# A change to a kernel

A Trainium2 kernel in Tile. Each change is traced through the code before it is run; then its result is given, and at the end why.

## The inputs

From the reference program:

~~~python
kernel_name = 'mk_gnn_resnorm_d4_gnn_r16_8f65f5'
~~~

The reference program's inputs, by name, type and shape:

~~~text
x: float32 [6250, 256]
src: int32 [106250]
dst: int32 [106250]
edge_type_16: int32 [106250]
edge_type_32: int32 [106250]
edge_weight1: float32 [106250, 1]
L0_gnn_W_l: float32 [256, 256]
L0_gnn_b_l: float32 [256]
L0_gnn_W_r: float32 [256, 256]
L0_gnn_gamma: float32 [256]
L0_gnn_beta: float32 [256]
L1_gnn_relvectors: float32 [16, 256]
L1_gnn_w_ih: float32 [768, 256]
L1_gnn_w_hh: float32 [768, 256]
L1_gnn_b_ih: float32 [768]
L1_gnn_b_hh: float32 [768]
L2_gnn_bases: float32 [8, 256, 256]
L2_gnn_w_comp: float32 [32, 8]
L3_gnn_W_qkv: float32 [256, 768]
L3_gnn_W_o: float32 [256, 256]
L3_gnn_ln1_g: float32 [256]
L3_gnn_ln1_b: float32 [256]
L3_gnn_W_i: float32 [256, 1024]
L3_gnn_W_out2: float32 [1024, 256]
L3_gnn_ln2_g: float32 [256]
L3_gnn_ln2_b: float32 [256]
~~~

## The kernel

This version passes the check below. Parts that the changes do not touch are left out, as marked.

~~~python
from contextlib import ExitStack
import numpy as np
import concourse.bass as bass
import concourse.tile as tile
from concourse import mybir
from concourse._compat import with_exitstack
F32 = mybir.dt.float32
F32R = mybir.dt.float32r
BF16 = mybir.dt.bfloat16
I32 = mybir.dt.int32
AF = mybir.ActivationFunctionType
ALU = mybir.AluOpType
# ... lines 13 to 16 left out
PSUM = bass.MemoryType.PSUM
DRAM = bass.MemoryType.DRAM
N, D, E = 6250, 256, 106250
NP = N + 128
K = 16
LB = 43
STEP = 128 * K - LB
G = -(-E // STEP)
# ... lines 25 to 29 left out
WD = WQ + LB + 128
NBAD = 10
# ... lines 32 to 34 left out
    return bass.AP(tensor=ap.tensor, offset=ap.offset, ap=[[0, p]] + [list(s) for s in ap.ap[1:]])
class _Gnn:
    def __init__(self, ctx, tc, a):
        self.ctx, self.tc, self.nc, self.a = ctx, tc, tc.nc, a
    def setup(self):
        nc, a = self.nc, self.a
        cp = self.cp = self.ctx.enter_context(self.tc.tile_pool(name="const", bufs=1))
        dp = self.ctx.enter_context(self.tc.tile_pool(name="dram", bufs=1, space=DRAM))
# ... lines 43 to 45 left out
        self.xq = dp.tile([NP, 4 * D], F32, name="xq")
        self.lanes = dp.tile([G, 4, 128], F32, name="lanes")
        self.pick = dp.tile([G * 4, 128, 2, 4, 128], BF16, name="pick")
# ... lines 49 to 57 left out
        self.slot = ep.tile([128, G, K], I32, name="slot")
# ... lines 59 to 67 left out
        self.ident = cp.tile([128, 128], F32, name="ident")
# ... lines 69 to 72 left out
        raw = cp.tile([128, G + 1], F32, name="raw")
# ... lines 74 to 80 left out
        with self.tc.tile_pool(name="setup", bufs=1) as sp:
# ... lines 82 to 86 left out
        self.w1 = xs.enter_context(self.tc.tile_pool(name="w1", bufs=1))
# ... lines 88 to 125 left out
        st = pool.tile([128, 6], F32, name="st")[0:n]
        nc.vector.bn_stats(st, y)
        mv = pool.tile([128, 2], F32, name="mv")[0:n]
# ... lines 129 to 142 left out
    def layer0(self, background):
# ... lines 144 to 146 left out
        with ExitStack() as ctx:
# ... lines 148 to 179 left out
                        S = sp.tile([128, 128], F32, name="S")
# ... lines 181 to 193 left out
                            pv = ps.tile([128, 2], F32, name="po")
                        S = sp.tile([128, 128], F32, name="S")
# ... lines 196 to 208 left out
                pt = ps.tile([128, 2, 128], F32, name="pt")
# ... lines 210 to 213 left out
                po = ps.tile([128, D], F32, name="po")
# ... lines 215 to 227 left out
                on = wk.tile([128, D], F32, name="on", bufs=2)
                nc.scalar.activation(on, ob, AF.Copy, scale=ss)
                pu = ps.tile([128, 2, 128], F32, name="pt")
# ... lines 231 to 244 left out
            with tc.tile_pool(name="ownp", bufs=1) as op:
# ... lines 246 to 255 left out
            A, B = (self.w1.tile([128, 2], F32, name=n) for n in "AB")
# ... lines 257 to 275 left out
        pt = ps.tile([128, 2, 128], F32, name="pt")[0:G, 0]
# ... lines 277 to 280 left out
    def close_up(self, pp):
# ... lines 282 to 284 left out
        with self.tc.tile_pool(name="close", bufs=1, side="right") as sp:
            for t in range(2):
                n = 4 * min(GB, G - GB * t)
                tile_ = lambda name, dt=I32, w=WD: sp.tile([4 * GB, w], dt, name=name)[0:n]
                def load(name, dt=I32, w=WD + 2):
                    v = tile_(name, dt, w)
                    nc.sync.dma_start(v, a[name][t, 0:n])
                    return v
# ... lines 293 to 306 left out
                sh, n1, m, P = tile_("sh"), tile_("n1", F32, WD + 1), tile_("m"), tile_("P")
# ... lines 308 to 325 left out
                W, A = src[:, 0:WD].bitcast(F32), sh
# ... lines 327 to 340 left out
                P = P[:, 0:WQ]
                def turned(out, v, add=None):
                    pt = pp.tile([128, 4, 128], F32, name="pt")[:, :, 0:n]
# ... lines 344 to 384 left out
        mv = pool.tile([128, 2, 2], F32, name="mvb")
# ... lines 386 to 397 left out
    def activate(self):
        nc, tc, a = self.nc, self.tc, self.a
        A, B = self.AB
# ... lines 401 to 404 left out
        with ExitStack() as ctx:
            pool = lambda n, b, **k: ctx.enter_context(tc.tile_pool(name=n, bufs=b, **k))
            wk, sm, ps = pool("l0k2", 3, reuse_waits="tile"), pool("l0m2", 6), pool("l0p2", 4, space=PSUM)
            ctx.enter_context(tc.manual_schedule(engines=ORDERED))
            xs, rT, pt, mv, hl, yn = self.residuals, {}, {}, {}, {}, {}
            def relu(q):
                rT[q] = wk.tile([128, 2, B3, 128], F32, name="rT")
                for h in range(2):
                    nc.scalar.activation(rT[q][:, h, 0:size(q)], outT[:, q * B3:q * B3 + size(q), h], AF.Relu,
                                         bias=B[:, h:h + 1], scale=A[:, h:h + 1])
# ... lines 415 to 421 left out
            def stats(q):
                mv[q] = sm.tile([128, B3, 2], F32, name="mvs")
                st = sm.tile([128, B3, 6], F32, name="st")
# ... lines 425 to 428 left out
            def root(q):
                nc.scalar.activation(mv[q][:, 0:size(q), 1], mv[q][:, 0:size(q), 1], AF.Sqrt, bias=self.eps(1e-5))
            def shift(q):
                n = size(q)
                nc.vector.reciprocal(mv[q][:, 0:n, 1], mv[q][:, 0:n, 1])
                nc.vector.scalar_tensor_tensor(mv[q][:, 0:n, 0], mv[q][:, 0:n, 0], -1.0, mv[q][:, 0:n, 1], ALU.mult, ALU.mult)
            def norm(q):
                n = size(q)
                nc.scalar.activation(yn[q][:, 0], pt[q][0][:, 0], AF.Identity,
                                     bias=mv[q][:, 0, 0:1], scale=mv[q][:, 0, 1:2])
# ... lines 439 to 443 left out
            def high(q):
                n = size(q)
                hl[q] = wk.tile([128, B3, 2, D], F32R, name="hl")
# ... lines 447 to 459 left out
    def weights1(self, ps):
        nc, tc, a = self.nc, self.tc, self.a
        wp = self.w1
# ... lines 463 to 469 left out
        with tc.tile_pool(name="l1b", bufs=1) as sp:
# ... lines 471 to 477 left out
            for c in range(3):
                pr = ps.tile([128, D], F32, name="po")[0:16]
# ... lines 480 to 488 left out
    def layer1(self):
        nc, tc, a = self.nc, self.tc, self.a
        load = self.weights2()
        with ExitStack() as ctx:
            pool = lambda n, b, **k: ctx.enter_context(tc.tile_pool(name=n, bufs=b, **k))
            wp, ps = pool("l1w", 1), pool("l1p", 1, space=PSUM)
# ... lines 495 to 501 left out
            sp, wk, sm, gp = pool("l1s", 24), pool("l1k", 2), pool("l1m", 4), pool("l1g", 20)
            ctx.enter_context(tc.manual_schedule(engines=ORDERED))
            chunks = [(g, j) for g in range(G) for j in range(OWN)]
            AHEAD = 10
            o, ready = {}, {}
            def fetch(g, j):
# ... lines 508 to 513 left out
                S = sp.tile([128, 128], F32R, name="S")
# ... lines 515 to 518 left out
            def add(g, j):
# ... lines 520 to 522 left out
                t, S, Sb = ready.pop((g, j))
# ... lines 524 to 531 left out
            def rows(g):
                nr = self.node0(g)
                hl = hls[g] = wk.tile([128, 2, D], F32, name="hl", bufs=3)
# ... lines 535 to 540 left out
            def gru(g):
# ... lines 542 to 550 left out
                pt = ps.tile([128, 4, 128], F32, name="pt")
# ... lines 552 to 589 left out
                st = sm.tile([128, 6], F32, name="st6")
                nc.vector.bn_stats(st, y)
                mv = sm.tile([128, 2], F32, name="mv")
# ... lines 593 to 602 left out
            load = load(wk)
# ... lines 604 to 620 left out
    def weights2(self):
        nc, tc, a = self.nc, self.tc, self.a
        st = self.stack2 = ExitStack()
        wp = st.enter_context(tc.tile_pool(name="w2", bufs=1, side="right"))
# ... lines 625 to 629 left out
        def load(pool):
            for b in range(8):
                self.split(pool, bases[:, :, b], a["bases"][b].rearrange("(h p) o -> p h o", p=128))
                yield
            for c in range(0, 3 * D, D):
                self.split(pool, Wqkv[:, :, :, c:c + D], a["Wqkv"].rearrange("(h p) o -> p h o", p=128)[:, :, c:c + D])
                yield
            nc.sync.dma_start(b2, _bc(a["ln2"][1:2]))
            wc = pool.tile([96, 8], F32, name="wc")
            for i in range(3):
                nc.sync.dma_start(wc[32 * i:32 * i + 32], a["wcomp"])
            for i in range(3):
                part = slice(32 * i, 32 * i + 32)
                nc.vector.tensor_copy(wc3[part], wc[part])
                for _ in range(i):
                    nc.vector.tensor_tensor(wc[part], wc[part], wc3[part], ALU.subtract)
                    nc.vector.tensor_copy(wc3[part], wc[part])
            yield
        return load
    def split(self, pool, out, src):
        nc = self.nc
        raw = pool.tile([128, 2, D], F32, name="raw", bufs=1)
        nc.sync.dma_start(raw, src)
        nc.scalar.copy(out[:, 0], raw)
        nc.vector.tensor_tensor(out[:, 1], raw, out[:, 0].bitcast(F32), ALU.subtract)
    def windows(self, pp):
# ... lines 656 to 658 left out
        with self.tc.tile_pool(name="winp", bufs=1) as sp:
# ... lines 660 to 663 left out
                pt = pp.tile([128, 4, 128], F32, name="pt").rearrange("p a b -> p (a b)")[:, 0:(g1 - g0) * K]
# ... lines 665 to 670 left out
    def slots(self, pp):
        nc = self.nc
        with self.tc.tile_pool(name="slotp", bufs=1, side="right") as sp:
# ... lines 674 to 677 left out
            ps = [pp.tile([128, 4, 128], F32, name="pt").rearrange("p a b -> p (a b)")[:, 0:n] for _ in range(2)]
# ... lines 679 to 693 left out
    def layer2(self):
        nc, tc, a = self.nc, self.tc, self.a
        load = self.weights3()
        with ExitStack() as ctx:
            pool = lambda n, b, **k: ctx.enter_context(tc.tile_pool(name=n, bufs=b, **k))
            wp, wk, sm = pool("l2w", 1), pool("l2k", 2), pool("l2m", 4)
            gp = pool("l2g", 13)
# ... lines 701 to 713 left out
            def at(step, rank, f, *args):
                plan.setdefault(step, []).append((rank, f, args))
            class Group:
# ... lines 717 to 774 left out
                def spread(o, i):
# ... lines 776 to 816 left out
                def combine(o, q):
                    if q == 0:
                        o.po = ps.tile([128, D], F32, name="po")
# ... lines 820 to 822 left out
                def stats(o, i):
                    if i == 0:
                        o.y = wk.tile([128, D], F32, name="y")
                        nc.vector.scalar_tensor_tensor(o.y, o.po, 0.0, o.x, ALU.max, ALU.add)
                        o.st = sm.tile([128, 6], F32, name="st")
                        nc.vector.bn_stats(o.st, o.y)
                    elif i == 1:
                        o.mv = sm.tile([128, 2], F32, name="mv")
# ... lines 831 to 833 left out
                def norm(o):
# ... lines 835 to 837 left out
                    o.xq = wk.tile([128, 4, D], F32, name="xq")
                    nc.scalar.activation(o.xq[:, 0], o.y, AF.Identity, bias=mv[:, 0:1], scale=mv[:, 1:2])
                def turn(o):
                    o.pt = ps.tile([128, 2, 128], F32, name="pt")
# ... lines 842 to 854 left out
                def query(o, i):
                    if i == 0:
                        o.pq = ps.tile([128, D], F32, name="pt")
# ... lines 858 to 871 left out
            small = [(h, i, j) for i, j in ((0, 0), (0, 1), (1, 0)) for h in range(2)]
            groups = [Group(g) for g in range(G)]
            for i in range(8):
                at(OWN * (4 + i) + 11, 9, next, load, None)
# ... lines 876 to 878 left out
    def sort(self):
        nc, tc, a = self.nc, self.tc, self.a
        W = NSORT // 128
        with ExitStack() as ctx:
            pp = ctx.enter_context(tc.tile_pool(name="sortp", bufs=2, space=PSUM))
# ... lines 884 to 888 left out
            sp = ctx.enter_context(tc.tile_pool(name="sort", bufs=1, side="right"))
# ... lines 890 to 895 left out
            pi = sp.tile([128, 1], I32, name="pi")
            nc.gpsimd.iota(pi, pattern=[[0, 1]], base=0, channel_multiplier=1)
            bit = sp.tile([128, 7], I32, name="bit")
            for m in range(7):
                nc.vector.tensor_scalar(bit[:, m:m + 1], pi, m, 1, ALU.logical_shift_right, ALU.bitwise_and)
# ... lines 901 to 916 left out
            def transpose():
                for q in range(W // 512):
                    pt = pp.tile([128, 4, 128], F32, name="pt")
                    for i in range(4):
                        nc.tensor.transpose(pt[:, i], buf[cur][:, (4 * q + i) * 128:(4 * q + i + 1) * 128], self.ident)
                    nc.scalar.copy(buf[1 - cur][:, q * 512:(q + 1) * 512], pt.rearrange("p a b -> p (a b)"))
            for k in range(1, 18):
# ... lines 924 to 926 left out
                elif k < 10:
# ... lines 928 to 930 left out
                elif k == 10:
# ... lines 932 to 962 left out
    def by_source(self, buf, pp):
# ... lines 964 to 971 left out
        at = lambda off, ap: bass.AP(tensor=keys.tensor, offset=keys.offset + off, ap=ap)
        with tc.tile_pool(name="bysrc", bufs=1) as sp:
# ... lines 974 to 976 left out
            nk = sp.tile([128, G], I32, name="nk")
            nc.sync.dma_start(nk, at(LB, [[0, 128], [STEP, G]]))
# ... lines 979 to 986 left out
            nc.vector.tensor_scalar(nk, nk, 13, 0x1FFF, ALU.logical_shift_right, ALU.bitwise_and)
            n3 = self.n3 = cp.tile([128, G + 1], F32, name="n3")
            nc.vector.tensor_copy(n3[:, 0:G], nk)
# ... lines 990 to 993 left out
            nc.vector.tensor_tensor(rel, ef, n3[:, 0:G, None].to_broadcast([128, G, K]), ALU.subtract)
# ... lines 995 to 1004 left out
            for i, j in ((0, 0), (1, K - 1)):
                col = sp.tile([128, G], F32, name=f"col{i}")
                nc.vector.tensor_copy(col, rel[:, :, j])
                pt = pp.tile([128, 4, 128], F32, name="pt")[0:G, 0]
                nc.tensor.transpose(pt, col, self.ident)
                nc.scalar.copy(ft[:, i], pt)
# ... lines 1011 to 1027 left out
    def pickers(self, g, ps, wk):
        nc = self.nc
        sts = []
        for q in range(6):
            for i in range(4):
                c = 4 * q + i
                if c < K:
                    if i == 0:
                        sts.append(wk.tile([128, 2, 4, 128], BF16, name="st", bufs=6))
# ... lines 1037 to 1040 left out
            if q > 1:
                st, n4 = sts[q - 2], min(4, K - 4 * (q - 2))
                pS = ps.tile([128, 4, 128], BF16, name="pS")
                for i in range(n4):
                    nc.tensor.transpose(pS[:, i], st[:, 0, i], self.identb)
                nc.scalar.copy(st[:, 1, 0:n4], pS[:, 0:n4])
                nc.sync.dma_start(self.pick[g * 4 + q - 2][:, :, 0:n4], st[:, :, 0:n4])
            yield
    def weights3(self):
        nc, tc, a = self.nc, self.tc, self.a
        self.stack3 = ExitStack()
        wp = self.stack3.enter_context(tc.tile_pool(name="l3w", bufs=1))
        def load():
            Wo = wp.tile([128, 2, D], F32, name="Wo")
            nc.sync.dma_start(Wo, a["Wo"].rearrange("(h p) o -> p h o", p=128))
            ln1 = wp.tile([128, 2, 2], F32, name="ln1")
            nc.sync.dma_start(ln1, a["ln1"])
# ... lines 1058 to 1067 stand in the diff
                yield
            steps, carry = [], []
            for i in range(2):
                steps.append(wp.tile([128, 8 * K + 1], F32, name=f"steps{i}"))
# ... lines 1072 to 1091 stand in the diff
            ctx.enter_context(tc.manual_schedule(engines=ORDERED | {mybir.EngineType.Pool}))
            plan = {}
            def at(step, rank, f, *args):
# ... lines 1095 to 1101 stand in the diff
                        at(s + j * 4 // 5 + 33, 3, o.add, j)
                    for q in range(NQ):
                        at(s + 4 * q - 11, 0, o.sources, q)
# ... lines 1105 to 1111 stand in the diff
                        at(s + p + 2, 3, o.multiply, p)
                    at(s + 14, 6, o.limits)
                    at(s + 19, 1, o.scan)
                    at(s + 21, 1, o.up)
                    at(s + 23, 1, o.across)
                    at(s + 25, 6, o.back)
                    at(s + 27, 1, o.weigh)
# ... lines 1119 to 1122 left out
                    at(s + 52, 4, o.project)
                    left = G - 1 - g
                    e = s + K * left
                    last = lambda n, *v: e + v[left] if left < len(v) else s + n
                    at(last(54, 53), 0, o.residual)
                    st = last(56, 53)
                    for i in range(2):
# ... lines 1130 to 1159 stand in the diff
                        o.row = nc.values_load(self_.n3i[0:1, g:g + 1], engines=SP, min_val=0, max_val=N,
                                               skip_runtime_bounds_check_because=CHECKED)
                        Q = wk.tile([128, 2, D], F32, name="Q", bufs=2)
                        nc.sync.dma_start(Q.rearrange("p h d -> p (h d)"), self_.xq[bass.ds(o.row, 128), 2 * D:])
                        o.Q = Q.bitcast(F32R)
                        o.s = wk.tile([128, 8, K], F32, name="s", bufs=3)
                    if j % 4 == 0:
# ... lines 1167 to 1176 stand in the diff
                    for j in range(p, min(p + 2, K)):
                        for h in range(2):
                            nc.tensor.matmul(pq[:, j - p], o.ST[j // 4][:, j % 4], o.Q[:, h], start=h == 0, stop=h == 1)
                def multiply(o, p):
                    q, n = p // 4, min(2, K - p)
                    if p % 4 == 0:
                        o.pr[q] = wk.tile([128, 4, D], F32, name="pr")
                    i = p % 4
                    nc.vector.tensor_tensor(o.pr[q][:, i:i + n], o.pq.pop(p)[:, 0:n], o.t[q][:, i:i + n, 0], ALU.mult)
                def reduce(o, q):
                    n = size(q)
                    nc.vector.tensor_reduce(o.s[:, :, 4 * q:4 * q + n].rearrange("p h j -> p j h"),
                                            o.pr.pop(q)[:, 0:n].rearrange("p j (h d) -> p j h d", h=8), AX.X, ALU.add)
                def limits(o):
                    o.ln = wk.tile([8, 4, 128], F32, name="ln")
                    src = self_.lanes[o.g]
                    nc.sync.dma_start(o.ln, bass.AP(tensor=src.tensor, offset=src.offset, ap=[[0, 8], [128, 4], [1, 128]]))
                    nc.scalar.copy(steps[o.g % 2][:, 0:8 * K].rearrange("p (h j) -> p h j", h=8),
                                   self_.step[:, o.g, None, :].to_broadcast([128, 8, K]))
                def scan(o):
                    st, s = steps[o.g % 2], o.s
                    m1 = wk.tile([128, 8, K], F32, name="m1", bufs=1)
                    nc.vector.tensor_tensor_scan(flat(m1), st[:, 0:8 * K], flat(s), -BIG, ALU.add, ALU.max)
                    m = o.m = wk.tile([128, 8, K], F32, name="m")
                    nc.vector.tensor_tensor_scan(flat(m)[:, ::-1], st[:, 1:][:, ::-1], flat(m1)[:, ::-1], -BIG, ALU.add, ALU.max)
                def up(o):
                    pl = o.pl = ps.tile([128, 512], F32, name="pl")
                    nc.tensor.transpose(pl[0:8, 0:128], o.m[:, :, K - 1], self_.ident)
                    nc.tensor.transpose(pl[0:8, 128:256], o.m[:, :, 0], self_.ident)
                def across(o):
                    up = o.pl[0:8, 0:256].rearrange("p (i n) -> p i n", i=2)
                    ca, ln = carry[o.g % 2], o.ln
                    nc.vector.tensor_tensor(ca[:, 0, 1:128], up[:, 0, 0:127], ln[:, 0, 1:128], ALU.add)
                    nc.vector.tensor_tensor(ca[:, 1, 0:127], up[:, 1, 1:128], ln[:, 1, 0:127], ALU.add)
                    co = o.co = wk.tile([8, 2, 128], F32, name="co", bufs=1)
                    nc.vector.tensor_tensor_scan(co[:, 0], ln[:, 2], ca[:, 0], -BIG, ALU.add, ALU.max)
                    nc.vector.tensor_tensor_scan(co[:, 1][:, ::-1], ln[:, 3][:, ::-1], ca[:, 1][:, ::-1], -BIG, ALU.add, ALU.max)
                def back(o):
                    for i in range(2):
                        nc.tensor.transpose(o.pl[:, 256 + 8 * i:264 + 8 * i], o.co[:, i], self_.ident[0:8, 0:8])
                def weigh(o):
# ... lines 1218 to 1224 left out
                    nc.vector.tensor_tensor(s, s, m, ALU.subtract)
                def exp(o):
                    nc.scalar.activation(o.s, o.s, AF.Exp, scale=1.0 / 32.0 ** 0.5)
                    o.weights(0)
                def weights(o, q):
                    n = size(q)
# ... lines 1231 to 1240 stand in the diff
                    if q:
                        o.weights(q)
                    vw = o.vw[q]
                    w = o.s[:, :, 4 * q:4 * q + n].rearrange("p h j -> p j h")
                    e = nc.gpsimd if q == NQ - 1 else nc.vector
                    e.tensor_tensor(vw[:, 0:n, 0:D].rearrange("p j (h d) -> p j h d", h=8),
                                            o.t[q][:, 0:n, 1].rearrange("p j (h d) -> p j h d", h=8),
                                            w[:, :, :, None].to_broadcast([128, n, 8, 32]), ALU.mult)
                def add(o, j):
                    if j == 0:
                        o.pa = ps.tile([128, D + 8], F32, name="pa")
                    nc.tensor.matmul(o.pa, o.S[j // 4][:, j % 4], o.vw[j // 4][:, j % 4], start=j == 0, stop=j == K - 1)
                def divide(o, i):
                    if i == 0:
                        o.x = nk.tile([128, D], F32, name="x")
                        nc.sync.dma_start(o.x, self_.xq[bass.ds(o.row, 128), 0:D])
                        o.dn = sm.tile([128, 8], F32, name="dn")
                        nc.vector.tensor_scalar(o.dn, o.pa[:, D:], 1e-30, None, ALU.max)
                    elif i == 1:
                        nc.vector.reciprocal(o.dn, o.dn)
                    else:
                        o.att = nk.tile([128, D], F32, name="att")
                        nc.vector.tensor_tensor(heads(o.att), heads(o.pa[:, 0:D]), o.dn[:, :, None].to_broadcast([128, 8, 32]), ALU.mult)
                def turn_att(o):
                    pt = ps.tile([128, 2, 128], F32, name="pt")
                    for h in range(2):
                        nc.tensor.transpose(pt[:, h], o.att[:, h * 128:(h + 1) * 128], self_.ident)
                    o.T = nk.tile([128, 2, 128], F32, name="T")
                    nc.scalar.copy(o.T, pt)
                def project(o):
                    o.po = ps.tile([128, D], F32, name="pt")
                    for h in range(2):
                        nc.tensor.matmul(o.po, o.T[:, h], Wo[:, h], start=h == 0, stop=h == 1)
                def residual(o):
                    o.y = nk.tile([128, D], F32, name="y")
                    nc.vector.tensor_tensor(o.y, o.po, o.x, ALU.add)
                def stats(o, i):
                    if i == 0:
                        o.six = sm.tile([128, 6], F32, name="st6")
                        nc.vector.bn_stats(o.six, o.y)
                    else:
                        o.mv = sm.tile([128, 2], F32, name="mv", bufs=8)
                        nc.vector.bn_aggr(o.mv, o.six)
# ... lines 1284 to 1322 stand in the diff
                        nc.vector.scalar_tensor_tensor(v, v, mv[:, 0:1], g2, ALU.subtract, ALU.mult)
                    elif i == 1:
                        nc.vector.reciprocal(mv[:, 1:2], mv[:, 1:2])
                    else:
                        nc.vector.scalar_tensor_tensor(v, v, mv[:, 1:2], o.x, ALU.mult, ALU.add)
                def shift(o, i):
                    if i == 0:
                        return nc.vector.reciprocal(o.mv[:, 1:2], o.mv[:, 1:2])
                    nc.vector.scalar_tensor_tensor(o.mv[:, 0:1], o.mv[:, 0:1], -1.0, o.mv[:, 1:2], ALU.mult, ALU.mult)
# ... lines 1332 to 1337 stand in the diff
                for _, f, args in sorted(plan[step], key=lambda e: e[0]):
                    f(*args)
    def note(self, col, v, op=ALU.max):
        self.nc.vector.tensor_reduce(self.bad[0:v.shape[0], col:col + 1], v, AX.XY if len(v.shape) == 3 else AX.X, ALU.max)
    def check_destinations(self):
        nc, tc = self.nc, self.tc
        W = NSORT // 128
        with tc.tile_pool(name="chk", bufs=1) as sp:
# ... lines 1346 to 1351 left out
            nc.vector.tensor_tensor(t, d[:, 1:], d[:, 0:W], ALU.subtract)
# ... lines 1353 to 1367 left out
    def check_sources(self):
        nc, tc = self.nc, self.tc
        with tc.tile_pool(name="chk3", bufs=1) as sp:
            c = sp.tile([128, G], F32, name="c")
            nc.vector.tensor_tensor(c, self.n3[:, 1:], self.n3[:, 0:G], ALU.subtract)
# ... lines 1373 to 1377 left out
    def verdict(self):
        nc, tc = self.nc, self.tc
        with tc.tile_pool(name="ver", bufs=1) as sp, tc.tile_pool(name="verp", bufs=1, space=PSUM) as pp:
# ... lines 1381 to 1385 left out
            pr = pp.tile([1, NBAD], F32, name="pr")
            nc.tensor.transpose(pr, col, self.ident[0:NBAD, 0:NBAD])
            one = sp.tile([1, 1], F32, name="one")
            nc.vector.tensor_reduce(one, pr, AX.X, ALU.add)
# ... lines 1390 to 1392 left out
    def general(self):
# ... lines 1394 to 1399 left out
        with ExitStack() as ctx:
            pool = lambda n, b, **k: ctx.enter_context(tc.tile_pool(name=n, bufs=b, **k))
            wp, wk, ps = pool("gw", 1), pool("gk", 1), pool("gp", 1, space=PSUM)
# ... lines 1403 to 1408 left out
            idb = wp.tile([128, 128], F32, name="low")
            nc.vector.tensor_tensor(idb, self.iof, self.iop, ALU.is_lt)
            def load(name, src, shape, **k):
                t = wp.tile(shape, F32, name=name)
                nc.sync.dma_start(t, src)
                return t
            def fill(acc, v):
                w = acc.shape[1]
                z = wp.tile([128, w], F32, name=f"fill{w}")
                nc.vector.memset(z, v)
                with tc.For_i(0, TR, 128) as i:
                    nc.sync.dma_start(acc[bass.ds(i, 128), :], z)
            def chunk(i, key):
                e = wk.tile([128, 4], I32, name="e")
                nc.sync.dma_start(e, a["edges"][bass.ds(i, 128), :])
# ... lines 1424 to 1427 left out
                pt = ps.tile([128, 128], F32, name="pt")
                nc.tensor.transpose(pt, kb, self.ident)
                M = wk.tile([128, 128], F32, name="M")
# ... lines 1431 to 1435 left out
                nc.vector.tensor_tensor(r[:, 1:2], r[:, 1:2], kf, ALU.subtract)
                nc.vector.tensor_tensor(r[:, 1:2], r[:, 1:2], r[:, 0:1], ALU.mult)
                nc.vector.tensor_tensor(r[:, 1:2], r[:, 1:2], kf, ALU.add)
                row = wk.tile([128, 1], I32, name="row")
                nc.vector.tensor_copy(row, r[:, 1:2])
                return e, M, row
# ... lines 1442 to 1445 left out
            def combine(acc, row, M, v, op=ALU.add):
                w = v.shape[1]
                t = fetch(f"r{w}", acc, row, w)
# ... lines 1449 to 1455 left out
                put(acc, row, t)
            def put(acc, row, t):
                nc.gpsimd.indirect_dma_start(out=acc, out_offset=bass.IndirectOffsetOnAxis(ap=row, axis=0),
# ... lines 1459 to 1463 left out
            def rows(name, table, i, n, w):
                t = wk.tile([128, w], F32, name=name)
                nc.sync.dma_start(t[0:n], table[bass.ds(i, n), :])
                return t
            def turned(name, v, n):
                w = v.shape[1] // 128
                t = wk.tile([128, w, 128], F32, name=name)
                for h in range(w):
                    pt = ps.tile([128, 128], F32, name="pt")
                    nc.tensor.transpose(pt[:, 0:n], v[0:n, h * 128:(h + 1) * 128], self.ident[0:n, 0:n])
                    nc.vector.tensor_copy(t[:, h, 0:n], pt[:, 0:n])
                return t
            def product(out, terms, n):
                for i, (l, r) in enumerate(terms):
                    nc.tensor.matmul(out[0:n], l[:, 0:n], r, start=i == 0, stop=i == len(terms) - 1)
            def norm(y, n, eps):
                mv = self.norm_stats(wk, y[0:n], eps)
                nc.vector.tensor_scalar(y[0:n], y[0:n], mv[:, 0:1], mv[:, 1:2], ALU.subtract, ALU.mult)
# ... lines 1482 to 1484 left out
            with tc.For_i(0, EC, 128) as i:
                e, M, row = chunk(i, 1)
# ... lines 1487 to 1489 left out
                combine(accs[D + 1], row, M, v)
            Wl, Wr = load("gWl", w2(a["WlT"]), [128, 2, D]), load("gWr", w2(a["WrT"]), [128, 2, D])
            bl = load("gbl", _bc(a["bl"]), [128, D])
            gam, bet = load("ggam", _bc(a["bn"][0:1]), [128, D]), load("gbet", _bc(a["bn"][1:2]), [128, D])
            tot = wp.tile([128, 2, D], F32, name="gtot")
            nc.vector.memset(tot, 0.0)
            def sage(i, n):
# ... lines 1497 to 1500 left out
                nc.vector.reciprocal(d[0:n], d[0:n])
                nc.vector.tensor_scalar(g[0:n, 0:D], g[0:n, 0:D], d[0:n], None, ALU.mult)
                gT, xT = turned("gT", g[:, 0:D], n), turned("xT", x, n)
                po = ps.tile([128, D], F32, name="po")
                product(po, list(zip(two(gT), two(Wl))) + list(zip(two(xT), two(Wr))), n)
                o = wk.tile([128, D], F32, name="o")
                nc.vector.tensor_tensor(o[0:n], po[0:n], bl[0:n], ALU.add)
# ... lines 1508 to 1512 left out
                nc.vector.reciprocal(d[0:n], d[0:n])
                nc.vector.tensor_scalar(o[0:n], o[0:n], d[0:n], None, ALU.mult)
                nc.vector.tensor_tensor(tot[0:n, 0], tot[0:n, 0], o[0:n], ALU.add)
                nc.sync.dma_start(mid[bass.ds(i, n), :], o[0:n])
            blocks(sage)
            onem = wp.tile([128, 128], F32, name="onem")
            nc.vector.memset(onem, 1.0)
            mean = wp.tile([128, 2, D], F32, name="gmean")
            def total(j):
                po = ps.tile([128, D], F32, name="po")
                nc.tensor.matmul(po, onem, tot[:, j], start=True, stop=True)
                nc.vector.tensor_scalar(mean[:, j], po, 1.0 / N, None, ALU.mult)
            total(0)
            def spread(i, n):
# ... lines 1527 to 1547 left out
            with tc.For_i(0, EC, 128) as i:
                e, M, row = chunk(i, 1)
# ... lines 1550 to 1555 left out
            def gru(i, n):
# ... lines 1557 to 1561 left out
                for out, l, W, b in ((gi, rT, Wih, bih), (gh, hT, Whh, bhh)):
                    for c in range(3):
                        po = ps.tile([128, D], F32, name="po")
# ... lines 1565 to 1582 left out
            with tc.For_i(0, EC, 128) as i:
                e, M, row = chunk(i, 1)
# ... lines 1585 to 1594 left out
            def rgcn(i, n):
# ... lines 1596 to 1598 left out
                po = ps.tile([128, D], F32, name="po")
# ... lines 1600 to 1607 left out
                    pc = ps.tile([128, D], F32, name="po")
# ... lines 1609 to 1614 left out
            with tc.For_i(0, EC, 128) as i:
                e, M, row = chunk(i, 0)
# ... lines 1617 to 1628 left out
                    pt = ps.tile([128, 128], F32, name="pt")
# ... lines 1630 to 1635 left out
            with tc.For_i(0, EC, 128) as i:
                e, M, row = chunk(i, 0)
# ... lines 1638 to 1645 left out
            Wo, Wi = load("gWo", w2(a["Wo"]), [128, 2, D]), load("gWi", w2(a["Wi"]), [128, 2, 1024])
            Wu = load("gWu", w2(a["Wu"]), [128, 8, D])
            lns = [load(f"gln{i}", _bc(r), [128, D]) for i, r in enumerate(
                (a["lnr"][0:1], a["lnr"][1:2], a["ln2"][0:1], a["ln2"][1:2]))]
            def last(i, n):
                g = rows("g264", accs[D + 8], i, n, D + 8)
                x = rows("x", xs[2], i, n, D)
                d = wk.tile([128, 8], F32, name="s8")
                nc.vector.tensor_scalar(d[0:n], g[0:n, D:], 1e-30, None, ALU.max)
                nc.vector.reciprocal(d[0:n], d[0:n])
                o = wk.tile([128, D], F32, name="o")
                nc.vector.tensor_tensor(heads(o)[0:n], heads(g[:, 0:D])[0:n], d[0:n, :, None].to_broadcast([n, 8, 32]), ALU.mult)
                oT = turned("gT", o, n)
                po = ps.tile([128, D], F32, name="po")
                product(po, list(zip(two(oT), two(Wo))), n)
                p = wk.tile([128, D], F32, name="sq")
                nc.vector.tensor_tensor(p[0:n], po[0:n], x[0:n], ALU.add)
                norm(p, n, 1e-12)
                nc.vector.tensor_tensor(p[0:n], p[0:n], lns[0][0:n], ALU.mult)
                nc.vector.tensor_tensor(p[0:n], p[0:n], lns[1][0:n], ALU.add)
                pT = turned("xT", p, n)
                u = wk.tile([128, 1024], F32, name="u1024")
                for c in range(4):
                    pi = ps.tile([128, D], F32, name="po")
                    product(pi, [(pT[:, k], Wi[:, k, c * D:(c + 1) * D]) for k in range(2)], n)
                    nc.scalar.activation(u[0:n, c * D:(c + 1) * D], pi[0:n], AF.Gelu)
                uT = turned("zT", u, n)
                po = ps.tile([128, D], F32, name="po")
                product(po, list(zip(two(uT), two(Wu))), n)
                y = wk.tile([128, D], F32, name="y")
                nc.vector.tensor_tensor(y[0:n], po[0:n], p[0:n], ALU.add)
                norm(y, n, 1e-12)
                nc.vector.tensor_tensor(y[0:n], y[0:n], lns[2][0:n], ALU.mult)
                nc.vector.tensor_tensor(y[0:n], y[0:n], lns[3][0:n], ALU.add)
                nc.vector.tensor_tensor(y[0:n], y[0:n], x[0:n], ALU.add)
                norm(y, n, 1e-5)
                nc.sync.dma_start(a["out"][bass.ds(i, n), :], y[0:n])
# ... lines 1683 to 1740 left out
def _layout(x, src, dst, edge_type_16, edge_type_32, edge_weight1, **w):
    src, dst = np.asarray(src), np.asarray(dst)
    pick = STEP * np.arange(G)[:, None] + np.arange(128 * K)[None]
# ... lines 1744 to 1750 left out
        at = STEP * np.arange(2 * GB)[:, None] + (0 if same else WQ) * np.arange(4)[None]
# ... lines 1752 to 1806 left out
~~~

## The check

Each version is built for the chip and then run in the instruction-level simulator with its race detector on. The run must end, and the outputs must be finite and agree with the reference within bounds. A version can fail by a data race, a semaphore race, a deadlock, NaN or inf, wrong values, a read of memory that it has not written, or a refusal by the build. The simulator fills memory that was never written with NaN and refuses most reads of bytes that still belong to an earlier tile. Tile gives a tile its slot at its first write; tiles of one tag take their slots in the order in which the code first writes them, while other ready work may be reordered; a deadlock over slots is found when the kernel is built.

## Change 1, to the kernel above

~~~diff
--- before.py
+++ after.py
@@ -1058,10 +1058,6 @@
             g2 = wp.tile([128, D], F32, name="g2")
             nc.sync.dma_start(g2, _bc(a["ln2"][0:1]))
             yield
-            Wi = wp.tile([128, 2, 1024], F32, name="Wi")
-            for h in range(2):
-                nc.sync.dma_start(Wi[:, h], a["Wi"][128 * h:128 * h + 128])
-                yield
             Wu = wp.tile([128, 8, D], F32, name="Wu")
             for h in range(0, 8, 4):
                 nc.sync.dma_start(Wu[:, h:h + 4], a["Wu"].rearrange("(h p) o -> p h o", p=128)[:, h:h + 4])
@@ -1072,20 +1068,23 @@
                 nc.vector.memset(steps[i][:, 8 * K:], -BIG)
                 carry.append(wp.tile([8, 2, 128], F32, name=f"carry{i}"))
                 nc.vector.memset(carry[i], -BIG)
-            self.w3 = Wo, Wi, Wu, ln1, g2, steps, carry
+            self.w3 = Wo, Wu, ln1, g2, steps, carry
             yield
         return load()
     def layer3(self):
         nc, tc, a = self.nc, self.tc, self.a
         NQ = -(-K // 4)
-        AHEAD = 8
+        AHEAD = 6
+        PAIRED = (G - 5) // 2 * 2
         self.eps(1e-12)
         with ExitStack() as ctx:
             pool = lambda n, b, **k: ctx.enter_context(tc.tile_pool(name=n, bufs=b, reuse_waits="tile", **k))
-            wk, sm, nk = pool("l3k", 2), pool("l3m", 3), pool("l3n", 2)
-            gp = pool("l3g", 11)
+            wp, wk, sm, nk = pool("l3v", 1), pool("l3k", 2), pool("l3m", 3), pool("l3n", 2)
+            gp = pool("l3g", 10)
             ps = pool("l3p", 1, space=PSUM)
-            Wo, Wi, Wu, ln1, g2, steps, carry = self.w3
+            Wo, Wu, ln1, g2, steps, carry = self.w3
+            Wi = wp.tile([128, 2, 2, 1024], F32R, name="Wi")
+            small = [(h, i, j) for i, j in ((0, 0), (0, 1), (1, 0)) for h in range(2)]
             flat = lambda v: v.rearrange("p h j -> p (h j)")
             heads = lambda v: v.rearrange("p (h d) -> p h d", h=8)
             size = lambda q: min(4, K - 4 * q)
@@ -1095,7 +1094,7 @@
                 plan.setdefault(step, []).append((rank, f, args))
             class Group:
                 def __init__(o, g):
-                    o.g, o.t, o.st, o.ST, o.S, o.vw, o.pq, o.pr = g, {}, {}, {}, {}, {}, {}, {}
+                    o.g, o.t, o.st, o.ST, o.S, o.vw, o.pq, o.pr, o.u = g, {}, {}, {}, {}, {}, {}, {}, {}
                     s = K * g
                     for j in range(K):
                         at(s + j - AHEAD, 0, o.fetch, j)
@@ -1105,7 +1104,7 @@
                         at(s + 4 * q - 7, 5, o.turn, q)
                         at(s + 4 * q + 5, 4, o.reduce, q)
                         at(s + 3 * q + 21, 5, o.pick, q)
-                        at(s + 3 * q + 27, 5, o.spread, q)
+                        at(s + 3 * q + 25, 5, o.spread, q)
                         at(s + (31, 34, 36, 37)[q], 4, o.scale, q)
                     for p in range(0, K, 2):
                         at(s + p, 2, o.query, p)
@@ -1130,30 +1129,44 @@
                         at(st, 2 + i, o.stats, i)
                     at(last(60, 54), 7, o.root, 1e-12)
                     ce = last(64, 55)
-                    at(ce, 4.5, o.center, 0)
-                    at(ce + 1, 1, o.center, 1)
-                    at(last(66, 57), 4, o.turn_pre)
-                    wi, n = last(69, 59, 55), 4 if left < 2 else 2
-                    for c in range(0, 8, n):
-                        at(wi + c, 4, o.widen, c, n)
-                    na = last(75, 66, 60)
-                    for c in range(9):
-                        at(na + (c // 2 if left < 2 else c), 4, o.narrow, c)
-                    st = last(87, 72, 66, 52)
+                    for i in range(3):
+                        at(ce + (i > 1), (4.5, 4.7, 0)[i], o.center, i)
+                    at(last(67, 57), 4, o.turn_pre)
+                    if g < PAIRED and g % 2 == 0:
+                        late = 16
+                    elif g < PAIRED:
+                        late = 0
+                        at(s + 70, 2.5, o.split)
+                        at(s + 77, 4.2, o.keep)
+                        for c in range(8):
+                            at(s + 72 + 4 * c, 4, o.widen2, c)
+                        for n in range(16):
+                            at(s + 80 + n // 4 * 8 + (0, 1, 3, 4)[n % 4], 4.3, o.narrow2, n)
+                        at(s + 108, 4, o.copy2)
+                    else:
+                        late = 0
+                        wi, n = last(0, 59, 55, 38, 29, 20), 4 if left < 2 else 2
+                        for c in range(0, 8, n):
+                            at(wi + c, 4, o.widen, c, n)
+                        na = last(0, 66, 60, 45, 36, 27)
+                        for c in range(9):
+                            at(na + c // 2, 4, o.narrow, c)
+                    s += late
+                    st = last(108, 72, 66, 52, 42, 33)
                     for i in range(2):
-                        at(st, 3 * i, o.stats, i)
-                    at(last(92, 73, 73, 54), 7, o.root, 1e-12)
-                    se = last(99, 75, 75, 59, 49)
+                        at(st, 2.5 + 2.5 * i, o.stats, i)
+                    at(last(108, 73, 73, 54, 44, 44), 7, o.root, 1e-12)
+                    se = last(115, 75, 75, 59, 49, 48)
                     for i in range(3):
                         at(se, 2 + 1.5 * i, o.second, i)
-                    st = last(102, 76, 76, 60, 51)
+                    st = last(118, 76, 76, 60, 51, 50)
                     for i in range(2):
                         at(st, 2.5 + i, o.stats, i)
-                    at(last(108, 77, 77, 73, 54), 7, o.root, 1e-5)
-                    sh = last(112, 78, 78, 75, 58)
+                    at(last(124, 77, 77, 73, 54, 54), 7, o.root, 1e-5)
+                    sh = last(128, 78, 78, 75, 58, 58)
                     for i in range(2):
                         at(sh, 2.5 + 1.5 * i, o.shift, i)
-                    at(last(114, 79, 79, 76, 60), 6, o.store)
+                    at(last(130, 79, 79, 76, 60, 60), 6, o.store)
                 def fetch(o, j):
                     g, q = o.g, j // 4
                     if j == 0:
@@ -1167,10 +1180,10 @@
                         o.t[q] = gp.tile([128, 4, 2, D], F32, name="t")
                     self_.gather(o.t[q][:, j % 4].rearrange("p h d -> p (h d)"), self_.kv[0:N], self_.idx3[:, g, j:j + 1])
                 def sources(o, q):
-                    o.st[q] = wk.tile([128, 4, 128], BF16, name="st", bufs=3)
+                    o.st[q] = wk.tile([128, 4, 128], BF16, name="st")
                     nc.sync.dma_start(o.st[q][:, 0:size(q)], self_.pick[o.g * 4 + q][:, 1, 0:size(q)])
                 def turn(o, q):
-                    o.ST[q] = wk.tile([128, 4, 128], F32R, name="ST", bufs=4)
+                    o.ST[q] = wk.tile([128, 4, 128], F32R, name="ST", bufs=3)
                     nc.scalar.copy(o.ST[q][:, 0:size(q)], o.st[q][:, 0:size(q)])
                 def query(o, p):
                     pq = o.pq[p] = ps.tile([128, 2, D], F32, name="pq", bufs=3)
@@ -1231,10 +1244,10 @@
                     vw = o.vw[q] = wk.tile([128, 4, D + 8], F32, name="vw", bufs=3)
                     nc.scalar.copy(vw[:, 0:n, D:], o.s[:, :, 4 * q:4 * q + n].rearrange("p h j -> p j h"))
                 def pick(o, q):
-                    o.st[q] = wk.tile([128, 4, 128], BF16, name="sb", bufs=3)
+                    o.st[q] = wk.tile([128, 4, 128], BF16, name="sb")
                     nc.sync.dma_start(o.st[q][:, 0:size(q)], self_.pick[o.g * 4 + q][:, 0, 0:size(q)])
                 def spread(o, q):
-                    o.S[q] = wk.tile([128, 4, 128], F32, name="S", bufs=4)
+                    o.S[q] = wk.tile([128, 4, 128], F32, name="S", bufs=3)
                     nc.scalar.copy(o.S[q][:, 0:size(q)], o.st[q][:, 0:size(q)])
                 def scale(o, q):
                     n = size(q)
@@ -1284,39 +1297,73 @@
                 def root(o, e):
                     nc.scalar.activation(o.mv[:, 1:2], o.mv[:, 1:2], AF.Sqrt, bias=self_.eps(e))
                 def center(o, i):
-                    if i == 0:
-                        return nc.vector.reciprocal(o.mv[:, 1:2], o.mv[:, 1:2])
-                    nc.vector.tensor_scalar(o.y, o.y, o.mv[:, 0:1], o.mv[:, 1:2], ALU.subtract, ALU.mult)
+                    if i < 2:
+                        return o.shift(i)
+                    nc.scalar.activation(o.y, o.y, AF.Identity, bias=o.mv[:, 0:1], scale=o.mv[:, 1:2])
                 def turn_pre(o):
-                    pre = o.pre = nk.tile([128, 2, 128], F32, name="pre")
+                    n = o.g % 2 if o.g < PAIRED else 0
+                    if n:
+                        o.pre, o.hl = groups[o.g - 1].pre, groups[o.g - 1].hl
+                    else:
+                        o.pre = nk.tile([128, 2, 2, 128], F32, name="pre")
+                        if o.g < PAIRED:
+                            o.hl = nk.tile([128, 2, 2, 2, 128], F32R, name="hl")
                     pt = ps.tile([128, 512], F32, name="pl")[:, 0:256].rearrange("p (h n) -> p h n", h=2)
                     for h in range(2):
                         nc.tensor.transpose(pt[:, h], o.y[:, h * 128:(h + 1) * 128], self_.ident)
                     for h in range(2):
-                        nc.scalar.activation(pre[:, h], pt[:, h], AF.Identity, bias=ln1[:, h, 1:2], scale=ln1[:, h, 0:1])
+                        nc.scalar.activation(o.pre[:, h, n], pt[:, h], AF.Identity, bias=ln1[:, h, 1:2], scale=ln1[:, h, 0:1])
+                    if o.g < PAIRED:
+                        nc.scalar.copy(o.hl[:, 0, :, n], o.pre[:, :, n])
+                def split(o):
+                    nc.vector.tensor_tensor(o.hl[:, 1], o.pre, o.hl[:, 0].bitcast(F32), ALU.subtract)
+                def keep(o):
+                    o.pu = ps.tile([128, 2, D], F32, name="pu")
+                    for n in range(2):
+                        for h in range(2):
+                            nc.tensor.matmul(o.pu[:, n, h * 128:(h + 1) * 128], o.pre[:, h, n], self_.ident,
+                                             start=n + h == 0, stop=False)
+                def widen2(o, c):
+                    if c % 2 == 0:
+                        o.pi = ps.tile([128, 2, D], F32, name="pi")
+                    for k, (h, i, j) in enumerate(small):
+                        nc.tensor.matmul(o.pi[:, c % 2], Wi[:, i, h, c * 128:(c + 1) * 128],
+                                         o.hl[:, j, h].rearrange("p g n -> p (g n)"), start=k == 0, stop=k == 5)
+                    if c % 2:
+                        o.u[c // 2] = nk.tile([128, 2, D], F32, name="u", bufs=3)
+                        nc.scalar.activation(o.u[c // 2], o.pi, AF.Gelu)
+                def narrow2(o, n):
+                    c, i = n // 2, n % 2
+                    nc.tensor.matmul(o.pu[:, i], o.u[c // 2][:, c % 2, i * 128:(i + 1) * 128], Wu[:, c], start=False, stop=n == 15)
+                def copy2(o):
+                    y = nk.tile([128, 2, D], F32, name="yb")
+                    nc.scalar.copy(y, o.pu)
+                    for p, i in ((groups[o.g - 1], 0), (o, 1)):
+                        p.y = y[:, i]
+                        p.load_x()
+                def load_x(o):
+                    o.x = nk.tile([128, D], F32, name="xb")
+                    nc.sync.dma_start(o.x, self_.xq[bass.ds(o.row, 128), D:2 * D])
                 def widen(o, c, n):
-                    if c == 0:
-                        o.u = nk.tile([128, 8, 128], F32, name="u")
-                    if n == 2:
-                        pi = ps.tile([128, 2, 128], F32, name="pi")
-                    else:
-                        pi = ps.tile([128, 2, D], F32, name="pq", bufs=3).rearrange("p i (j n) -> p (i j) n", j=2)
+                    if c % 4 == 0:
+                        o.u[c // 4] = nk.tile([128, 2, D], F32, name="u", bufs=3).rearrange("p i (j n) -> p (i j) n", j=2)
+                    pi = ps.tile([128, 2, D], F32, name="pi" if n == 2 else "pq", bufs=1 if n == 2 else 3)
+                    pi = pi.rearrange("p i (j n) -> p (i j) n", j=2)[:, 0:n]
                     for i in range(n):
                         for h in range(2):
-                            nc.tensor.matmul(pi[:, i], Wi[:, h, (c + i) * 128:(c + i + 1) * 128], o.pre[:, h],
+                            nc.tensor.matmul(pi[:, i], self_.Wi[:, h, (c + i) * 128:(c + i + 1) * 128], o.pre[:, h, 0],
                                              start=h == 0, stop=h == 1)
-                    nc.scalar.activation(o.u[:, c:c + n], pi, AF.Gelu)
+                    nc.scalar.activation(o.u[c // 4][:, c % 4:c % 4 + n], pi, AF.Gelu)
                 def narrow(o, c):
                     if c == 0:
-                        o.po = ps.tile([128, D], F32, name="pu")
+                        o.po = ps.tile([128, 2, D], F32, name="pu")[:, 0]
                     if c < 8:
-                        return nc.tensor.matmul(o.po, o.u[:, c], Wu[:, c], start=c == 0, stop=False)
+                        return nc.tensor.matmul(o.po, o.u[c // 4][:, c % 4], Wu[:, c], start=c == 0, stop=False)
                     for h in range(2):
-                        nc.tensor.matmul(o.po[:, h * 128:(h + 1) * 128], o.pre[:, h], self_.ident, start=False, stop=h == 1)
-                    o.y = nk.tile([128, D], F32, name="y2", bufs=3)
+                        nc.tensor.matmul(o.po[:, h * 128:(h + 1) * 128], o.pre[:, h, 0], self_.ident, start=False, stop=h == 1)
+                    o.y = nk.tile([128, 2, D], F32, name="yb")[:, 0]
                     nc.scalar.copy(o.y, o.po)
-                    o.x = nk.tile([128, D], F32, name="xb")
-                    nc.sync.dma_start(o.x, self_.xq[bass.ds(o.row, 128), D:2 * D])
+                    o.load_x()
                 def second(o, i):
                     v, mv = o.y, o.mv
                     if i == 0:
@@ -1332,6 +1379,20 @@
                 def store(o):
                     nc.scalar.activation(o.y, o.y, AF.Identity, bias=o.mv[:, 0:1], scale=o.mv[:, 1:2])
                     nc.sync.dma_start(a["out"][bass.ds(o.row, 128), :], o.y)
+            def load(i):
+                self_.raw = nk.tile([128, 2, D], F32, name="u", bufs=3).rearrange("p i n -> p (i n)")
+                nc.sync.dma_start(self_.raw, a["Wi"][128 * (i // 2):128 * (i // 2) + 128, i % 2 * 512:i % 2 * 512 + 512])
+            def parts(i):
+                to = lambda j: Wi[:, j, i // 2, i % 2 * 512:i % 2 * 512 + 512]
+                nc.scalar.copy(to(0), self_.raw)
+                nc.vector.tensor_tensor(to(1), self_.raw, to(0).bitcast(F32), ALU.subtract)
+            def whole():
+                self_.Wi = gp.tile([128, 4, 2, D], F32, name="t").rearrange("p i j n -> p (i j n)").rearrange("p (h n) -> p h n", h=2)
+                nc.sync.dma_start(self_.Wi, a["Wi"].rearrange("(h p) n -> p h n", p=128))
+            for i in range(4):
+                at(40 + 8 * i, 0, load, i)
+                at(46 + 8 * i, 4, parts, i)
+            at(K * (G - 1) + 5, 0, whole)
             self_ = self
             groups = [Group(g) for g in range(G)]
             for step in sorted(plan):
~~~

### Trace

1. Inventory of the diff, in order.
 - weights3: the 8 KiB `Wi` tile and its loads go; the `w3` tuple loses `Wi`.
 - layer3 head: `AHEAD` 8→6, new `PAIRED`, pool `l3v`, `l3g` 11→10, split `Wi` in F32R, `small`.
 - Group init: `o.u` becomes a dict; `spread` moves from +27 to +25.
 - Schedule: `center` gets three parts; `split`, `keep`, `widen2`, `narrow2`, `copy2` for pairs; `late`; every later `last(...)` call changes.
 - Bufs: `st` 3→2, `ST` 4→3, `sb` 3→2, `S` 4→3.
 - Bodies: `center` through `shift` plus ACT, `turn_pre` with shared `pre`/`hl`, PSUM tags `pu` and `pi` at [128,2,D], tag `u` at bufs 3, `yb`, `xb`.
 - Tail: `load`, `parts`, `whole`, the last taking a `t` slot.

2. Numbers. STEP = 2048 − 43 = 2005, G = ceil(106250/2005) = 53, PAIRED = 48//2*2 = 48. Groups 0..47 are paired, with left from 52 to 5. Groups 48..52 have left 4..0. For left ≥ 5, `last(108, 72, 66, 52, 42, 33)` has five tail values and gives s + 108. `last(0, ...)` is only called for left 0..4, where a tail value exists, so its zero is never used.

3. Does `late` reach `last`? `s` is a local that the lambda closes over, so `s += late` changes later results while `e` stays. For the pair 0 and 1: group 0 gets st = 16 + 108 = 124, group 1 gets st = 16 + 108 = 124. `copy2` of group 1 is also at 16 + 108 = 124. All three share one step.

4. What is the order within step 124? The loop emits `sorted(plan[step], key=lambda e: e[0])`, so lower ranks come first. `at(st, 2.5 + 2.5 * i, o.stats, i)` puts `stats(0)` at 2.5 and `stats(1)` at 5. `at(s + 108, 4, o.copy2)` stands at 4. The last `narrow2`, n = 15, is at 16 + 80 + 24 + 4 = 124 with rank 4.3. The emitted order is stats(0) of both groups, copy2, narrow2(15), stats(1). Two suspicions arise: stats(0) precedes the rebinding of `o.y`, and copy2 precedes the last product.

5. What does `stats(0)` read at step 124? `nc.vector.bn_stats(o.six, o.y)`. Only `residual` (tile "y") has set `o.y` by then; `p.y = y[:, i]` runs in copy2, at rank 4. So the read is of the tile "y" that `center(2)` normalised and `turn_pre` transposed. Its statistics, not those of the feed-forward result, would go into `second`, which works on the new `o.y`. The values are wrong on that account alone.

6. Is that old tile still held? `o.y = nk.tile([128, D], F32, name="y")` lies in `nk = pool("l3n", 2)`: two slots, and the old `y2` tag is gone. First writes come in `residual` at s + 54:
 - group 0 at step 70, slot 0;
 - group 1 at step 86, slot 1;
 - group 2 at step 102, which needs the slot of group 0;
 - group 3 at step 118, which needs the slot of group 1.
 Without the late read, group 0 would be done at `turn_pre`, step 67, before its own residual at 70? That comparison mixes bases.

7. Correction to step 6: group 0 has s = 0, so its residual is at step 54, center at 64 and 65, turn_pre at 67. Group 1 writes at 70, group 2 at 86, group 3 at 102. Group 2's first write at 86 needs the slot of group 0. Without the stray read that slot is free after 67. With it, the last accessor of group 0's tile is `bn_stats` at step 124, and a release follows all accessors of a tile.

8. Follow the wait. `residual` of group 2 is a VectorE `tensor_tensor` emitted at step 86, and `bn_stats` of group 0 is a VectorE instruction emitted at step 124. The block runs under `manual_schedule(engines=ORDERED | {mybir.EngineType.Pool})`, so an ordered engine keeps emitted order. The residual waits for a slot that is released only by an instruction behind it on the same queue. The Trainium skill's PSUM page states that the VectorE queue is strict FIFO, so the later read cannot overtake. The cycle is closed, and a slot deadlock is found at build. The members of ORDERED stand in a part left out; the name, with Pool added to it, indicates the other engines.

9. Middle and last pair. Group 24 (s = 384): residual at 438, stats(0) at 384 + 16 + 108 = 508, group 26 residual at 470. Group 46 (s = 736): stats(0) at 860, group 48 residual before it, since left = 4 gives `last(54, 53)` = s + 54 = 822. The same cycle at every pair.

10. copy2 against narrow2(15). `nc.scalar.copy(y, o.pu)` is traced before the matmul with c = 7, i = 1, so dependencies make the copy see pu without that term. The odd group would lose the last 128 of 1024 features. This is a second fault that needs the build to succeed.

11. PSUM. `pu` is [128,2,256] F32 = 2 KiB, one bank. `keep` starts only at n + h = 0, which clears the bank's bits; the other three blocks find clear bits and overwrite, and narrow2 adds. That follows the skill's first idiom for groups in one bank. `widen2` starts per half of `pi`, when the other half is already complete, so no sum is lost. Tags: pq 3, pl, pa, pt, pu, pi make 8 banks.

12. Smaller rings. `S` at 3: spread(3) at s + 34 takes the slot of S[0], last used by add(3) at s + 33 + 12//5 = s + 35; PE reaches that from vw[0], scaled at s + 31, without needing spread(3). `ST` at 3: turn(3) at s + 5, ST[0] is done at s + 2. `st` and `sb` at 2: turn(0) at s − 7 precedes sources(2) at s − 3, and spread(0) at 25 precedes pick(2) at 27.

13. `t` at 10: t[0] is free after s + 31, its successor (group +2, q = 2) writes at s + 34. `whole` at s + 5 of group 52 takes the slot of group 50's q = 1, freed at s50 + 34 against a write at s50 + 37. Fresh `Wi`: the last `parts` at 46 + 24 = 70 precedes the first widen2 at 16 + 72 = 88, and all four quarters are written in both planes. No unwritten read there. The SBUF total cannot be formed from the printed lines.

14. Weighing. The stray bn_stats read before copy2 holds tile "y" past the first write two groups later, on one in-order queue with two slots; it is met at the build. The wrong statistics and the missing last product would follow only if the schedule could be built. The forecast is a deadlock over the slots of "y", with wrong values as the alternative.

Verdict before the run: it deadlocks (chance of passing: 4 in 100).

### Result

The version deadlocked.

~~~text
DeadlockException: Deadlock detected!
Tile ln_41919 (needed by I-41920, InstDMACopy from kernel.py::1206) is waiting for a slot of tag 'ln' (without tag= or offset=, a tile's tag is its name) of pool 'l3k' (bufs=2); all of that tag's slots are held by ln_41400, ln_41650.
Tile Q_41845 (needed by I-41846, InstDMACopy from kernel.py::1176) is waiting for a slot of tag 'Q' (without tag= or offset=, a tile's tag is its name) of pool 'l3k' (bufs=2); all of that tag's slots are held by Q_41336, Q_41573.
Tile y_41509 (needed by I-41510, InstTensorTensor from kernel.py::1289) is waiting for a slot of tag 'y' (without tag= or offset=, a tile's tag is its name) of pool 'l3n' (bufs=2); all of that tag's slots are held by y_41039, y_41278.
Tile sb_41648 (needed by I-41649, InstDMACopy from kernel.py::1248) is waiting for a slot of tag 'sb' (without tag= or offset=, a tile's tag is its name) of pool 'l3k' (bufs=2); all of that tag's slots are held by sb_41554, sb_41597.
Tile st_41689 (needed by I-41690, InstDMACopy from kernel.py::1184) is waiting for a slot of tag 'st' (without tag= or offset=, a tile's tag is its name) of pool 'l3k' (bufs=2); all of that tag's slots are held by st_41559, st_41626.
Tile t_41698 (needed by I-41701, InstDMACopy from kernel.py::121) is waiting for a slot of tag 't' (without tag= or offset=, a tile's tag is its name) of pool 'l3g' (bufs=10); all of that tag's slots are held by t_41102, t_41150, t_41206, t_41280, t_41339, t_41387, t_41439, t_41511, t_41576, t_41637.
If the tiles on a line above must be live at the same time, raise bufs= for their tag or give some of them another tag.
  line 1864, in kernel: with tile.TileContext(nc) as tc:
~~~

## Trying a fix

Steps 5 to 8: `residual` I-41510 awaits y_41039 or y_41278, held for `stats` before `copy2`. Step 10's late product must also precede it. `narrow` at 859 similarly inverts `pu`; tail results exceed two `yb` slots. Earlier products and idle `hl` slots cure these without more SBUF.

~~~diff
--- before.py
+++ after.py
@@ -1142,6 +1142,6 @@
                             at(s + 72 + 4 * c, 4, o.widen2, c)
                         for n in range(16):
-                            at(s + 80 + n // 4 * 8 + (0, 1, 3, 4)[n % 4], 4.3, o.narrow2, n)
-                        at(s + 108, 4, o.copy2)
+                            at(s + 78 + n // 4 * 8 + (0, 1, 3, 4)[n % 4], 4.3, o.narrow2, n)
+                        at(s + 107, 4, o.copy2)
                     else:
                         late = 0
@@ -1362,5 +1362,5 @@
                     for h in range(2):
                         nc.tensor.matmul(o.po[:, h * 128:(h + 1) * 128], o.pre[:, h, 0], self_.ident, start=False, stop=h == 1)
-                    o.y = nk.tile([128, 2, D], F32, name="yb")[:, 0]
+                    o.y = nk.tile([128, 2, D], F32, name="yb" if 0 < G - 1 - o.g < 3 else "hl")[:, 0]
                     nc.scalar.copy(o.y, o.po)
                     o.load_x()
~~~

The last product at +106 and `copy2` at +107 precede `stats` at +108. At 859 equal rank keeps group 47's `copy2` before group 48's `narrow`. Groups 48, 49 and 52 use `hl`, free after 852 and 892; groups 50 and 51 find `yb` free. No slot is added. SBUF total, SP registers held longer and left-out lines remain the risks, so passing is somewhat likelier than failing. Chance of passing: 66 in 100.

The patched version passed the check.

The run confirms that the build orders the patched version and its values pass; it was not run on a chip. The patch cures the fault: product, `copy2` and `stats` now stand in dependency order at +106, +107 and +108. It keeps the paired work and its slot counts; group 52 can write `hl` only once a tail store frees a slot. The run tests neither the `hl` hunk nor the `pu` cure alone.

## Why change 1 failed

In Tile a slot is freed only after its tile's last accessor, so on one in-order engine that accessor may not be emitted behind the write that needs the slot. The `ln`, `Q`, `sb`, `st` and `t` lines of the message are likely consequences: `across`, for one, stands at s + 23 on VectorE, step 87 for group 4, behind group 2's `residual` at 86. In the kernel before the change, `narrow` rebinds group 0's `o.y` at step 83, before its `stats` at 87.

On a chip. The build stops while the instructions are being ordered, so no program exists and nothing reaches a chip.

The trace in hindsight. The forecast was right, by the right cause. Steps 4, 5, 7 and 8 decided it. Step 6 is false: "group 0 at step 70", then 86, 102 and 118; residuals of groups 0 to 3 are at 54, 70, 86 and 102, as step 7 corrects. Step 8 guessed the members of `ORDERED`, which are left out; the `y` line of the message agrees with it. Step 10's second fault, `copy2` ahead of `narrow2(15)`, is real in the code but not run; the patched version lacks it, since `narrow2(15)` is at +106 and `copy2` at +107. Step 12's closing of the smaller rings is not contradicted, since the patched version keeps those counts; the `sb` and `st` waits are likely downstream. The trace did not carry its slot count to the tail for `pu` and `yb`, where group 48's first `narrow` at 859 stood before group 47's `copy2` at 860.

To carry over. When a schedule table is renumbered, sort each shared step by rank and check that the callback rebinding a tile handle runs before those that are meant to read the new tile. A stale read also prolongs the old tile's slot, so compare its step with the first write `bufs` tiles later in that tag, whether that write is on the same engine or on one whose later work the stale read waits for.
